# A change to a kernel

A Trainium2 kernel in raw Bass. Each change is traced through the code before it is run; then its result is given, and at the end why.

## The inputs

From the reference program:

~~~python
kernel_name = 'mk_decoder_preln_d4_seqx_r8_9bbc5f'
~~~

The reference program's inputs, by name, type and shape:

~~~text
x: float32 [8, 128, 128]
ctx_2048: float32 [8, 120, 256]
mask_BxS2_if0: int32 [8, 120]
mask_BxS2_ik0: int32 [8, 120]
L0_attn_W_Q: float32 [128, 128]
L0_attn_W_K: float32 [128, 128]
L0_attn_W_V: float32 [128, 128]
L0_attn_W_O: float32 [128, 128]
L0_xattn_W_in: float32 [128, 128]
L0_xattn_b_in: float32 [128]
L0_xattn_g_res: float32 [128]
L0_xattn_g_init: float32 [256]
L0_ffn_gate_w: float32 [128, 8]
L0_ffn_gate_b: float32 [8]
L0_ffn_w1: float32 [8, 128, 512]
L0_ffn_b1: float32 [8, 512]
L0_ffn_w2: float32 [8, 512, 128]
L0_ffn_b2: float32 [8, 128]
L1_attn_ln1_g: float32 [128]
L1_attn_ln1_b: float32 [128]
L1_attn_ln2_g: float32 [128]
L1_attn_ln2_b: float32 [128]
L1_attn_W1: float32 [128, 512]
L1_attn_b1: float32 [512]
L1_attn_W2: float32 [512, 128]
L1_attn_b2: float32 [128]
L1_xattn_b: float32 [1]
L1_ffn_router_w: float32 [8, 128]
L1_ffn_router_b: float32 [8]
L1_ffn_lang_w: float32 [4, 128]
L1_ffn_lang_b: float32 [4]
L1_ffn_w1: float32 [8, 128, 512]
L1_ffn_b1: float32 [8, 512]
L1_ffn_w2: float32 [8, 512, 128]
L1_ffn_b2: float32 [8, 128]
L2_attn_W_in: float32 [128, 512]
L2_attn_conv_w: float32 [4, 256, 256]
L2_attn_conv_b: float32 [256]
L2_attn_W_x: float32 [256, 96]
L2_attn_W_dt: float32 [64, 256]
L2_attn_b_dt: float32 [256]
L2_attn_A_log: float32 [256, 16]
L2_attn_D: float32 [256]
L2_attn_W_out: float32 [256, 128]
L2_xattn_Wq: float32 [128, 1024]
L2_xattn_Wkv: float32 [256, 2048]
L2_xattn_null_kv: float32 [2, 64]
L2_xattn_Wout: float32 [1024, 128]
L2_xattn_ln_scale: float32 [128]
L2_xattn_ln_bias: float32 [128]
L2_ffn_shared_w1: float32 [256, 128]
L2_ffn_shared_w2: float32 [128, 256]
L2_ffn_expert_w1: float32 [8, 256, 128]
L2_ffn_expert_w2: float32 [8, 128, 256]
L2_ffn_router_w: float32 [8, 128]
L2_ffn_ln_gamma: float32 [128]
L2_ffn_ln_beta: float32 [128]
L3_attn_w_qkv: float32 [128, 384]
L3_attn_w_out: float32 [128, 128]
L3_xattn_W_in: float32 [128, 128]
L3_xattn_b_in: float32 [128]
L3_xattn_g_res: float32 [128]
L3_xattn_g_init: float32 [256]
L3_ffn_Wg: float32 [128, 8]
L3_ffn_bg: float32 [8]
L3_ffn_W1: float32 [8, 128, 512]
L3_ffn_b1: float32 [8, 512]
L3_ffn_W2: float32 [8, 512, 128]
L3_ffn_b2: float32 [8, 128]
~~~

## The kernel

This version passes the check below. Parts that the changes do not touch are left out, as marked.

~~~python
from contextlib import ExitStack
import numpy as np
import concourse.bass as bass
from concourse import mybir
F32 = mybir.dt.float32
F32R = mybir.dt.float32r
BF16 = mybir.dt.bfloat16
I32 = mybir.dt.int32
U16 = mybir.dt.uint16
ACT = mybir.ActivationFunctionType
ALU = mybir.AluOpType
AX = mybir.AxisListType
P = 128
B, S, D = 8, 128, 128
TOK = B * S
M, CTX = 120, 256
LN_EPS = 1e-5
HALF = 512
DEPOOL_EPS = 0.001
NEG = -1e30
PT0, OB, MB = 4, 6, 7
class Signal:
    def __init__(self, sem):
        self.sem, self.total = sem, 0
    def take(self, count):
        base = self.total
        self.total += count
        return Share(self.sem, base)
class Share:
    def __init__(self, sem, base):
        self.sem, self.base = sem, base
    def upto(self, n):
        return self.sem, n + self.base
class Chain:
    def __init__(self, eng, sem):
        self.eng, self.sem, self.base, self.n = eng, sem, 0, 0
# ... lines 37 to 40 left out
    def settle(self):
        if self.i is None:
# ... lines 43 to 61 left out
class Norm:
    def __init__(self, k, src=None, again=False, eps=LN_EPS):
        self.k, self.src, self.again, self.eps = k, k.x if src is None else src, again, eps
# ... lines 65 to 67 left out
    def vector(self, dve, meanwhile=None):
# ... lines 69 to 75 left out
        if meanwhile is not None:
            meanwhile(dve)
        dve.wait_ge(*self.rstd_ready.upto(1))
        for b in range(B):
            dve.tensor_scalar(k.xn[:, b, :], self.src[:, b, :], k.mv[:, b, 0:1], k.rstd[:, b:b + 1],
# ... lines 81 to 86 left out
def token_stats(k, dve, src, bs):
    for b in bs:
        k.dchain.step(dve.bn_stats(k.bn[:, b, :], src[:, b, :]))
# ... lines 90 to 92 left out
class Turn:
# ... lines 94 to 97 left out
    def tensor(self, pe):
        k = self.k
        for b in range(B):
            pe.wait_ge(*self.norm.xn_ready.upto(b + 1))
# ... lines 102 to 112 stand in the diff
    def __init__(self, k, norm, turn, kind, setup=None):
        self.k, self.norm, self.turn, self.kind = k, norm, turn, kind
        self.setup = setup
        self.H = 8 if kind == "context" else 16
# ... lines 117 to 119 left out
        self.scale = 1.0 / np.sqrt(8.0) if kind in ("rope", "packed") else 1.0
        self.proj = kind in ("rope", "packed")
        self.v = k.ctx.rearrange("t (b n) -> t b n", b=B)[:, :, P:CTX] if kind == "context" else k.v_tok if self.proj else k.xn
        self.q_all = k.q_all if self.proj else k.xnT
        self.k_all = k.k_all if self.proj else k.ctxT[:, 0, :] if kind == "context" else k.xnT
# ... lines 125 to 157 left out
    def tensor(self, pe):
# ... lines 159 to 161 left out
        if self.setup:
            self.setup.tensor_counts(pe)
            k.arrived(pe, "masks")
# ... lines 165 to 194 left out
    def project_values(self, pe, wv):
        k = self.k
        for b in range(B):
            m = pe.matmul(k.ps[:, 6 + b // 4, b % 4 * P:(b % 4 + 1) * P], k.xnT[:, b * P:(b + 1) * P], wv,
# ... lines 199 to 201 left out
    def project_queries(self, pe, weights):
        k = self.k
        for h in range(2):
            for j, w in enumerate(weights):
# ... lines 206 to 208 left out
                pe.matmul(k.ps[:, bank, :], w, k.xnT[:, h * HALF:(h + 1) * HALF], start=True, stop=True)\
                    .then_inc(self.qk_done.sem, 1)
    def scores(self, pe, i, p, u):
# ... lines 212 to 225 left out
        for j, (q, kb) in enumerate(passes):
            m = pe.matmul(out, q[p][g, :], kb[p][g, 0:self.per, 0:self.T], start=not mask and j == 0, stop=j == 2)
        m.then_inc(self.s_done.sem, 1)
    def turn_weights(self, pe, i, p, u):
# ... lines 230 to 234 left out
        for j in range(self.per):
            t = pe.transpose(k.ps[0:self.T, PT0 + u % 2, j * P:(j + 1) * P],
                             k.p[p][:, u * self.per + j, 0:self.T], k.ident)
# ... lines 238 to 251 left out
    def out(self, pe, i, p):
# ... lines 253 to 258 left out
        else:
            y = pe.transpose(k.ps[:, MB, 0:P], k.oT, k.ident)
        y.then_inc(self.y_done.sem, 1)
    def vector(self, dve):
# ... lines 263 to 281 left out
        src = k.r if self.kind == "self" else k.x
        dve.wait_ge(*self.res_done.upto(B - 2))
        token_stats(k, dve, src, range(B - 2))
# ... lines 285 to 289 left out
        token_stats(k, dve, src, range(B - 2, B))
# ... lines 291 to 303 left out
    def keys(self, dve):
        k = self.k
        if self.kind == "packed":
            for h in range(2):
                dve.wait_ge(*self.qk_done.upto(2 * h + 2))
                dve.tensor_copy(k.k_all[:, h * HALF:(h + 1) * HALF], k.ps[:, 2 * h + 1, :])\
# ... lines 310 to 317 left out
        for h in range(2):
            for j in range(2):
                q = slice((2 * j) * HALF, (2 * j + 1) * HALF)
                r = slice((2 * j + 1) * HALF, (2 * j + 2) * HALF)
# ... lines 322 to 326 left out
    def maxima(self, dve, i, p, u):
# ... lines 328 to 330 left out
        src = k.ps[:, u, :].rearrange("q (h t) -> q h t", t=P)[:, 0:self.per, 0:self.T]
        c.link(dve.tensor_reduce(k.mx[p][:, hs], src, AX.X, ALU.max))
        dve.tensor_scalar(k.nmx[p][:, hs], k.mx[p][:, hs], -self.scale, None, ALU.mult)\
            .then_inc(self.max_ready.sem, 1)
    def turned_weights(self, dve, i, p, u):
# ... lines 336 to 340 left out
        dve.tensor_copy(k.pT[0][0:self.T, :, :].rearrange("t h q -> t (h q)")[:, 0:n],
                        k.ps[0:self.T, PT0, 0:n]).then_inc(self.ptv_ready.sem, 1)
# ... lines 343 to 348 left out
    def residual(self, dve, i, p):
        k = self.k
        b = 2 * i + p
        base, dst = (k.xn, k.r) if self.kind == "self" else (k.x, k.x)
        dve.wait_ge(*self.y_done.upto(b))
        dve.tensor_tensor(dst[:, b - 1, :], base[:, b - 1, :], k.ps[:, MB, 0:P], ALU.add).then_inc(self.res_done.sem, 1)
# ... lines 355 to 422 left out
    def values_of(self, pool, i, p):
# ... lines 424 to 427 left out
        dst = strided(flat[0:self.T, :], self.H, P + self.dh, self.dh)
        src = self.v[0:self.T, bass.ds(b, 1), :].rearrange("t o (h d) -> t (o h) d", d=self.dh)
        pool.tensor_copy(dst, src).then_inc(self.vb_ready.sem, 1)
# ... lines 431 to 436 left out
    def scalar(self, act):
        if self.kind == "packed":
            self.queries(act)
        if self.proj:
            self.values(act)
        if self.setup:
            self.setup.scalar_index(act)
        if self.setup:
            self.setup.scalar_counts(act)
        for u in range(4):
            self.weights(act, 0, 0, u)
        def sequence(i, p):
            first, last, nxt = self.place(i, p)
            for u in range(4):
                if u % 2:
                    self.turned_weights_odd(act, i, p, u)
                if not last:
                    self.weights(act, *nxt, u)
            self.outputs(act, i, p)
        self.each(act, sequence, self.setup.scalar_second if self.setup else None)
# ... lines 457 to 462 left out
    def queries(self, act):
        k = self.k
        for h in range(2):
            act.wait_ge(*self.qk_done.upto(2 * h + 1))
            act.activation(k.q_all[:, h * HALF:(h + 1) * HALF], k.ps[:, 2 * h, :], ACT.Copy).then_inc(self.q_ready.sem, 1)
    def weights(self, act, i, p, u):
# ... lines 469 to 473 left out
        for j in range(self.per):
            h = u * self.per + j
            e = act.activation(k.p[p][:, h, 0:self.T], k.ps[:, u, j * P:j * P + self.T], ACT.Exp,
                               bias=k.nmx[p][:, h:h + 1], scale=float(self.scale))
        e.then_inc(self.p_ready.sem, 1)
    def turned_weights_odd(self, act, i, p, u):
# ... lines 480 to 484 left out
        act.activation(k.pT[1][0:self.T, :, :].rearrange("t h q -> t (h q)")[:, 0:n],
                       k.ps[0:self.T, PT0 + 1, 0:n], ACT.Copy).then_inc(self.pta_ready.sem, 1)
    def outputs(self, act, i, p):
# ... lines 488 to 491 left out
        act.activation(k.oT, k.ps[:, OB, 0:P], ACT.Copy).then_inc(self.oT_ready.sem, 1)
class Experts:
# ... lines 494 to 571 left out
    def biases(self, pe):
        k = self.k
        pe.wait_ge(*self.w_ready.upto(1))
        pe.transpose(k.ps[0:64, 7, 0:P], k.w[:, :], k.ident).then_inc(self.w_turned.sem, 1)
# ... lines 576 to 621 left out
    def scalar(self, act):
        k = self.k
        if self.kind == "gelu":
            self.exponentials(act, 0, k.lang)
        if self.kind == "gate":
            self.exponentials(act, 0, k.logit)
        if self.kind == "dense":
            self.hidden(act, 0, [1])
        else:
            if self.kind == "bit":
                self.hidden(act, 0, ["shared"], late=0)
            if self.b2:
                self.hidden(act, 0, [0, 1], late=1 if self.kind == "gelu" else None)
                act.wait_ge(*self.w_turned.upto(1))
                act.activation(k.wT_small, k.ps[0:64, 7, 0:P], ACT.Copy).then_inc(self.wT_ready.sem, 1)
            with act.Fori(1 if self.b2 else 0, 4) as i:
                self.hidden(act, i, [0, 1])
    def exponentials(self, act, r, arg):
        act.wait_ge(*self.l_ready.upto(r + 1))
        act.activation(arg[:, :, :], arg[:, :, :], ACT.Exp, scale=-1.0 if self.kind == "gate" else 1.0)\
            .then_inc(self.e_ready.sem, 1)
    def hidden(self, act, i, ps, late=None):
        k = self.k
        for p in ps:
            for h in range(2):
                n = self.item(i, p, h)
                act.wait_ge(*self.o_done.upto(n - 1))
                for c in range(self.nf):
                    act.wait_ge(*self.h_done.upto(self.nf * n + c + 1))
                    bias, scale = 0.0, 1.0
                    if p == "shared":
                        scale = k.bit_scale[:, c:c + 1]
                    elif self.kind == "bit":
                        scale = k.bit_scale[:, bass.ds((2 * i + p) * 2 + (2 + c) if h == 0 else i * 4 + (2 * p + 2 + c), 1)]
                    elif self.kind == "dense":
                        bias = k.cols[:, k.col["dense_b1"] + c:k.col["dense_b1"] + c + 1]
                    else:
                        j = k.col[self.kind + "_b1"] + c
                        bias = k.cols[:, bass.ds((2 * i + p) * 4 + j if h == 0 else i * 8 + (4 * p + j), 1)]
                    act.activation(k.hT[h][:, c, :], k.ps[:, c, :], self.func, bias=bias, scale=scale)\
                        .then_inc(self.h_ready.sem, 1)
                if late is not None and (p, h) == (ps[0], 0):
                    self.exponentials(act, late, k.logit)
    def vector(self, dve, stats=True, between=()):
# ... lines 666 to 668 left out
        for h in range(2):
            dve.wait_ge(*self.turn.xT_ready.upto(h + 1))
            self.split(dve, k.xnT, self.x_high, self.x_low, h * HALF).then_inc(self.x_split.sem, 1)
# ... lines 672 to 706 left out
    def split(self, dve, v, high, low, at):
        cols = slice(at, at + HALF)
# ... lines 709 to 732 left out
    def route(self, dve):
# ... lines 734 to 741 left out
        if self.kind == "gate":
# ... lines 743 to 789 left out
class Depool:
    def __init__(self, k, norm, turn, w_inT, setup=None):
        self.k, self.norm, self.turn, self.w_inT, self.setup = k, norm, turn, w_inT, setup
        self.bank = 2 if setup else 0
        self.y_done = k.sig["dp_y_done"].take(2)
    def tensor(self, pe):
        k = self.k
        for h in range(2):
# ... lines 798 to 802 left out
            else:
                pe.wait_ge(*k.pooled_ready.upto(h + 1))
                pe.matmul(k.ps[:, self.bank + h, :], k.ident, k.pooled3[:, 4 * h:4 * h + 4, :].rearrange("p b d -> p (b d)"),
                          start=True, stop=True)
        self.turn.tensor(pe)
        for b in range(B):
            pe.wait_ge(*self.turn.xT_ready.upto(b // 4 + 1))
            m = pe.matmul(k.ps[:, self.bank + b // 4, b % 4 * P:(b % 4 + 1) * P], k.xnT[:, b * P:(b + 1) * P], self.w_inT,
# ... lines 811 to 820 left out
class AfterNorm:
    def __init__(self, k, gain, bias, eps=LN_EPS):
        self.k, self.gain, self.bias, self.eps = k, gain, bias, eps
        self.var_ready = k.sig["var_ready"].take(1)
        self.rstd_ready = k.sig["rstd_ready"].take(1)
        self.bias_in = k.sig["an_bias_in"].take(1)
    def pool(self, pool):
        k = self.k
        pool.tensor_tensor(k.x[:, :, :], k.x[:, :, :], bcast(self.bias, 1, B), ALU.add).then_inc(self.bias_in.sem, 1)
# ... lines 830 to 845 left out
class DenseStart:
    def __init__(self, k, norm):
        self.k, self.norm = k, norm
        self.ready = k.sig["dense_start"].take(1)
# ... lines 850 to 856 left out
        dve.wait_ge(*self.ready.upto(1))
class Mamba:
    N, K, C = 16, 4, 2
    def __init__(self, k, norm, turn):
# ... lines 861 to 870 stand in the diff
        self.dl_done = t("dl_done", 2)
        self.dl_ready = t("dl_ready", 2)
        self.bc_done = t("bc_done", 2)
        self.bc_ready = t("bc_ready", 1)
# ... lines 875 to 889 left out
        self.yg_ready = t("yg_ready", 2)
        self.out_done = t("out_done", 2)
    def tensor(self, pe, beside):
        k = self.k
# ... lines 894 to 911 stand in the diff
        for c in range(2):
            for h in range(2):
                pe.wait_ge(*self.dl_ready.upto(h + 1))
                pe.matmul(k.ps[:, 2 * c + h, :], k.mb_wdt[:, c * P:(c + 1) * P], k.dlT[:, h * HALF:(h + 1) * HALF],
                          start=True, stop=True).then_inc(self.dt_done.sem, 1)
        self.narrow(pe, 6, k.wx3, 96, self.bc_done)
        pe.wait_ge(*self.bc_ready.upto(1))
        for bank in range(4, 8):
            pe.matmul(k.ps[:, bank, :], k.ident, k.zeros, start=True, stop=False)
        pe.wait_ge(*self.z_ready.upto(2))
        self.spread(pe, 0)
        with pe.Fori(0, self.N // 2 - 1) as i:
# ... lines 924 to 932 left out
        for b in range(B):
            for c in range(2):
                m = pe.matmul(k.ps[:, b // 4, b % 4 * P:(b % 4 + 1) * P], k.yg[:, c, b * P:(b + 1) * P],
                              k.mb_wout[:, c, :], start=c == 0, stop=c == 1)
            if b % 4 == 3:
# ... lines 938 to 943 stand in the diff
            for c in range(2):
                m = pe.matmul(k.ps[0:rows, bank + h, :], w[:, c, :], k.u[:, c, h * HALF:(h + 1) * HALF],
                              start=c == 0, stop=c == 1)
            m.then_inc(done.sem, 1)
    def spread(self, pe, n):
        k = self.k
        pe.wait_ge(*self.dbu_done.upto(2 * n))
        for h in range(2):
            m = pe.matmul(k.ps[:, h, :], k.sel[:, bass.ts(n, P)], k.bc3[:, h * HALF:(h + 1) * HALF],
# ... lines 953 to 955 left out
        for h in range(2):
            m = pe.matmul(k.ps[:, 2 + h, :], k.sel[:, bass.ts(n + self.N, P)], k.bc3[:, h * HALF:(h + 1) * HALF],
                          start=True, stop=True)
        m.then_inc(self.c_done.sem, 1)
    def sum_up(self, pe, n, last):
        k = self.k
        for c in range(2):
            pe.wait_ge(*self.sc_ready[c].upto(n + 1))
            for h in range(2):
                m = pe.matmul(k.ps[:, 4 + 2 * c + h, :], k.ident, k.sC[c][:, h * HALF:(h + 1) * HALF],
                              start=False, stop=last)
# ... lines 967 to 989 stand in the diff
                .then_inc(self.dl_ready.sem, 1)
        k.arrived(act, "mamba")
        act.activation(k.a_exp[:, :, :], k.a_log[:, :, :], ACT.Exp).then_inc(self.a_exp.sem, 1)
# ... lines 993 to 996 left out
        act.activation(k.bc3[0:96, :], k.ps[0:96, 6:8, :].rearrange("p a n -> p (a n)"), ACT.Copy)\
            .then_inc(self.bc_rounded.sem, 1)
        k.achain.settle()
        for c in range(2):
            act.activation(k.sp[:, c, :], k.sp[:, c, :], ACT.Ln, bias=k.one_col).then_inc(self.lg_ready.sem, 1)
        with act.Fori(0, self.N // 2) as i:
            for q in range(2):
                n = 2 * i + q
                for c in range(2):
                    act.wait_ge(*self.scanned[c].upto(n))
                    act.wait_ge(*self.started.upto(1))
                    act.activation(k.s_lasts[:, c, bass.ds(n, 1), :].rearrange("p o b -> p (o b)"), self.last_of(c), ACT.Copy)
                    act.activation(k.dA[c][:, :, 1:S], k.delta[:, c, :].rearrange("p (b t) -> p b t", t=S)[:, :, 1:S],
                                   ACT.Exp, scale=k.a_neg[:, bass.ds(n + 16 * c, 1)]).then_inc(self.dA_ready[c].sem, 1)
                    if c == 0:
                        act.wait_ge(*self.c_done.upto(n + 1))
                        act.wait_ge(*self.sc_ready[1].upto(n - 1))
                        act.activation(k.cb[q][:, :], k.ps[:, 2:4, :].rearrange("p a n -> p (a n)"), ACT.Copy)\
                            .then_inc(self.c_ready.sem, 1)
        for c in range(2):
            act.wait_ge(*self.scanned[c].upto(self.N))
            act.activation(k.s_lasts[:, c, self.N, :], self.last_of(c), ACT.Copy).then_inc(self.lasts_ready.sem, 1)
    def last_of(self, c):
        return self.k.s[c][:, :].rearrange("p (b t) -> p b t", t=S)[:, :, S - 1]
    def vector(self, dve):
# ... lines 1022 to 1032 left out
        src = k.ps[:, 6:8, :].rearrange("p a n -> p (a n)")
        c_.link(dve.tensor_tensor(k.rest[:, :], src[0:96, :], k.bc3[0:96, :], ALU.subtract))
# ... lines 1035 to 1061 left out
        for c in range(2):
# ... lines 1063 to 1070 left out
            dve.wait_ge(*self.gate_ready.upto(4))
            dve.tensor_tensor(k.yg[:, c, :], k.yg[:, c, :], k.gate[:, c, :], ALU.mult).then_inc(self.yg_ready.sem, 1)
        for h in range(2):
            dve.wait_ge(*self.out_done.upto(h + 1))
            c_.link(dve.tensor_tensor(k.x[:, 4 * h:4 * h + 4, :], k.x[:, 4 * h:4 * h + 4, :],
                                      k.ps[:, h, :].rearrange("s (b d) -> s b d", d=D), ALU.add))
# ... lines 1077 to 1089 stand in the diff
                for c in range(2):
                    pool.wait_ge(*self.scanned[c].upto(n + 1))
                    pool.wait_ge(*self.c_ready.upto(n + 1))
                    pool.wait_ge(*self.y_done[c].upto(n))
                    pool.tensor_tensor(k.sC[c][:, :], k.s[c][:, :], k.cb[q][:, :], ALU.mult)\
                        .then_inc(self.sc_ready[c].sem, 1)
class WideCross:
    H, DH, T = 16, 64, M + 1
# ... lines 1098 to 1127 left out
    def pool(self, pool):
        k = self.k
        pool.wait_ge(*self.turn.xT_ready.upto(2))
        k.arrived(pool, "null_k")
# ... lines 1132 to 1150 left out
    def tensor(self, pe):
# ... lines 1152 to 1159 left out
        k.arrived(pe, "null_v")
# ... lines 1161 to 1191 left out
    def first_keys(self, pe, h):
        k = self.k
        k.arrived(pe, "wide_cross")
# ... lines 1195 to 1199 left out
    def queries(self, pe, n, h, bank=SHARED):
# ... lines 1201 to 1203 left out
        for j in range(4):
            c = 4 * h + j
            m = pe.matmul(k.ps[:, bank, j * P:(j + 1) * P], k.wq[:, c * P:(c + 1) * P], k.xnT[:, bass.ts(n, P)],
# ... lines 1207 to 1226 left out
    def project_values(self, pe, h, bank):
        k = self.k
        for e in range(2):
            m = pe.matmul(k.ps[0:M, bank, :], k.cT[:, e, :], k.wkv[:, e, 1024 + h * HALF:1024 + (h + 1) * HALF],
# ... lines 1231 to 1243 left out
    def turn_weights(self, pe, b, u):
# ... lines 1245 to 1248 left out
        for j in range(4):
            t = pe.transpose(k.ps[0:self.T, PT0 + u % 2, j * P:(j + 1) * P], k.p[0][:, 4 * u + j, 0:self.T], k.ident)
# ... lines 1251 to 1309 left out
    def maxima(self, dve, n, u):
# ... lines 1311 to 1313 left out
        src = k.ps[:, u, :].rearrange("q (h t) -> q h t", t=P)[:, :, 0:self.T]
        k.dchain.link(dve.tensor_reduce(k.mx[0][:, hs], src, AX.X, ALU.max))
# ... lines 1316 to 1322 left out
    def turned_even(self, dve, b, u):
# ... lines 1324 to 1327 left out
        dve.tensor_copy(k.pT[0][0:self.T, :, :].rearrange("t h q -> t (h q)"), k.ps[0:self.T, PT0, :])\
# ... lines 1329 to 1339 left out
    def scalar(self, act):
        for u in range(4):
            self.weights(act, 0, u)
        with act.Fori(0, B - 1) as b:
            self.turned_odd(act, b, 1)
            self.keys_in(act, b + 1, 0)
            self.outputs(act, b, 0)
            self.weights(act, b + 1, 0)
            self.turned_odd(act, b, 3)
            self.keys_in(act, b + 1, 1)
            self.weights(act, b + 1, 1)
            self.values_in(act, b + 1, 0)
            self.outputs(act, b, 1)
            self.weights(act, b + 1, 2)
            self.values_in(act, b + 1, 1)
            self.weights(act, b + 1, 3)
        last = B - 1
        self.turned_odd(act, last, 1)
        self.outputs(act, last, 0)
        self.turned_odd(act, last, 3)
        self.outputs(act, last, 1)
    def keys_in(self, act, n, h, bank=SHARED):
        k = self.k
        act.wait_ge(*self.k_done.upto(2 * n + h + 1))
        act.activation(k.kT[:, 4 * h:4 * h + 4, 0:M], k.ps[:, bank, :].rearrange("p (c t) -> p c t", t=P)[:, :, 0:M],
                       ACT.Copy).then_inc(self.k_ready.sem, 1)
    def values_in(self, act, n, h, bank=SHARED):
        k = self.k
        act.wait_ge(*self.v_done.upto(2 * n + h + 1))
        act.activation(k.wv[0:M, h * HALF:(h + 1) * HALF], k.ps[0:M, bank, :], ACT.Copy).then_inc(self.v_ready.sem, 1)
    def weights(self, act, n, u):
        k = self.k
        act.wait_ge(*self.max_ready.upto(4 * n + u + 1))
        for j in range(4):
            h = 4 * u + j
            e = act.activation(k.p[0][:, h, 0:self.T], k.ps[:, u, j * P:j * P + self.T], ACT.Exp,
                               bias=k.nmx[0][:, h:h + 1], scale=0.125)
# ... lines 1377 to 1419 left out
class Setup:
# ... lines 1421 to 1448 left out
    def tensor_first(self, pe):
        k = self.k
        k.arrived(pe, "first")
        k.arrived(pe, "l0")
        for j in range(6):
            t = pe.transpose(k.ps[:, PT0 + j // 4, j % 4 * P:(j % 4 + 1) * P], k.w_raw[:, j, :], k.ident)
# ... lines 1455 to 1457 left out
    def tensor_index(self, pe):
        k = self.k
        pe.wait_ge(*self.idx_ready.upto(1))
        pe.transpose(k.ps[0:M, 1, 0:B], k.idx[0:B, :], k.ident[0:B, 0:B]).then_inc(self.idx_turned.sem, 1)
        pe.wait_ge(*self.idxT_ready.upto(1))
        pe.wait_ge(*self.flipped.upto(1))
    def scalar_first(self, act):
        k = self.k
        for j in range(2):
            act.wait_ge(*self.w_turned.upto(j + 1))
            n = 4 - 2 * j
            act.activation(k.wT[:, 4 * j:4 * j + n, :].rearrange("p j e -> p (j e)"), k.ps[:, PT0 + j, 0:n * P],
                           ACT.Copy).then_inc(self.w_ready.sem, 1)
    def scalar_index(self, act):
        k = self.k
        act.wait_ge(*self.idx_turned.upto(1))
        act.activation(k.idxT[0:M, :], k.ps[0:M, 1, 0:B], ACT.Copy).then_inc(self.idxT_ready.sem, 1)
    def vector_first(self, dve):
        k, c = self.k, self.k.dchain
        dve.wait_ge(*self.w_ready.upto(1))
        for j in range(2):
            src = k.wT[:, j, :].rearrange("p (h j) -> p h j", j=8)
            dst = k.w_flip[:, j, :].rearrange("p (h j) -> p h j", j=8)
            c.step(dve.tensor_scalar(dst[:, :, 0:4], src[:, :, 4:8], -1.0, None, ALU.mult))
            t = dve.tensor_copy(dst[:, :, 4:8], src[:, :, 0:4])
            c.step(t) if j == 0 else t.then_inc(self.flipped.sem, 1)
        k.arrived(dve, "lens")
# ... lines 1485 to 1489 left out
        k.arrived(dve, "ctx")
# ... lines 1491 to 1499 left out
    def tensor_counts(self, pe):
        k = self.k
        k.arrived(pe, "rows")
        pe.transpose(k.ps[:, 0, 0:NROWS], k.rows[0:NROWS, :], k.ident[0:NROWS, 0:NROWS]).then_inc(self.small_turned.sem, 1)
        k.arrived(pe, "routers")
        pe.transpose(k.ps[:, 6, 0:20], k.router_rows[0:20, :], k.ident[0:20, 0:20]).then_inc(self.small_turned.sem, 1)
# ... lines 1506 to 1509 left out
        k.arrived(pe, "pool_consts")
# ... lines 1511 to 1514 left out
    def scalar_counts(self, act):
        k = self.k
        act.wait_ge(*self.small_turned.upto(1))
        act.activation(k.cols[:, :], k.ps[:, 0, 0:NROWS], ACT.Copy).then_inc(self.small_ready.sem, 1)
        act.wait_ge(*self.small_turned.upto(2))
        act.activation(k.routerT[:, :], k.ps[:, 6, 0:20], ACT.Copy).then_inc(self.small_ready.sem, 1)
    def vector_counts(self, dve):
        k, c = self.k, self.k.dchain
        k.arrived(dve, "pool_consts")
# ... lines 1524 to 1543 left out
    def tensor_second(self, pe):
        k = self.k
        k.arrived(pe, "ctx")
        for b in range(B):
            for c in range(2):
# ... lines 1549 to 1551 left out
                t = pe.transpose(k.ps[:, j // 4 % 2, j % 4 * P:j % 4 * P + M],
                                 k.ctx[0:M, b * CTX + c * P:b * CTX + (c + 1) * P], k.ident[0:M, 0:M])
# ... lines 1554 to 1556 left out
        for b in range(B):
            t = pe.transpose(k.ps[0:M, 2 + b // 4, b % 4 * P:(b % 4 + 1) * P], k.pick[:, b, :], k.ident)
# ... lines 1559 to 1578 left out
    def scalar_second(self, act):
        k = self.k
        for j in range(4):
            act.wait_ge(*self.ctx_turned.upto(j + 1))
            src = k.ps[:, j % 2, :].rearrange("p (b c t) -> p c b t", b=2, c=2)[:, :, :, 0:M]
            dst = k.ctxT[:, :, 2 * j * M:2 * (j + 1) * M].rearrange("p c (b t) -> p c b t", t=M)
            for c in range(2):
                t = act.activation(dst[:, c], src[:, c], ACT.Copy)
            t.then_inc(self.ctxT_ready.sem, 1)
        for h in range(2):
            act.wait_ge(*self.pick_turned.upto(h + 1))
            act.activation(k.pickT[0:M, h * HALF:(h + 1) * HALF], k.ps[0:M, 2 + h, :], ACT.Copy)\
                .then_inc(self.pickT_ready.sem, 1)
    def scalar_third(self, act):
        k = self.k
        for h in range(2):
            act.wait_ge(*self.pooled_done.upto(h + 1))
            act.activation(k.pooled3[:, 4 * h:4 * h + 4, :].rearrange("p b d -> p (b d)"), k.ps[:, h, :], ACT.Copy)\
# ... lines 1597 to 1601 left out
    def filtered(self, dve, patches, gain, bias, ready):
        k, c = self.k, self.k.dchain
        k.arrived(dve, "wide")
        four = lambda v: v[0:M].rearrange("p (b d) -> p b d", d=D)
        for h in range(2):
            dve.wait_ge(*self.spread_done.upto(h + 1))
            c.step(dve.tensor_tensor(four(patches[:, h * HALF:(h + 1) * HALF]), four(k.ps[:, h, :]),
                                     bcast(k.wide[gain][0:M], 1, 4), ALU.mult))
        c.settle()
        dve.tensor_tensor(four(patches), four(patches), bcast(k.wide[bias][0:M], 1, B), ALU.add).then_inc(ready.sem, 1)
    def vector_mask(self, dve):
        k, c = self.k, self.k.dchain
        k.arrived(dve, "keys")
# ... lines 1615 to 1618 left out
class BitWeights:
# ... lines 1620 to 1626 left out
    def vector(self, dve):
        k, c = self.k, self.k.dchain
        k.arrived(dve, "bit")
        for j, (raw, n, width) in enumerate(((k.bit_raw1, 18, P), (k.bit_raw2, 9, 2 * P))):
# ... lines 1631 to 1635 left out
    def pool(self, pool):
        k, c = self.k, self.k.pchain
        pool.wait_ge(*self.scale_ready.upto(1))
        for j, (raw, n, width) in enumerate(((k.bit_raw1, 18, P), (k.bit_raw2, 9, 2 * P))):
            for t in range(n):
                q = slice(18 * j + t, 18 * j + t + 1)
                scale, times = (k.bit_scale[:, q], ALU.mult) if j else (1.0, ALU.mult)
                c.step(pool.tensor_scalar(k.bit_up[:, 0:width], raw[:, t, :], k.bit_half[:, q], scale, ALU.is_gt, times))
                c.link(pool.tensor_scalar(k.bit_down[:, 0:width], raw[:, t, :], k.bit_mhalf[:, q], scale, ALU.is_lt, times))
# ... lines 1645 to 1649 left out
    def tensor(self, pe):
        k = self.k
        pe.wait_ge(*self.rounded.upto(1))
        for e in range(9):
            if e >= 2:
                pe.wait_ge(*self.in_sbuf.upto(e - 1))
            for c in range(2):
                pe.transpose(k.ps[:, e % 2, c * P:(c + 1) * P], k.bit_raw1[:, 2 * e + c, :], k.ident)
            for c in range(2):
                t = pe.transpose(k.ps[:, e % 2, (2 + c) * P:(3 + c) * P], k.bit_raw2[:, e, c * P:(c + 1) * P], k.ident)
            t.then_inc(self.turned.sem, 1)
    def scalar(self, act):
        k = self.k
        for e in range(9):
            act.wait_ge(*self.turned.upto(e + 1))
            act.activation(k.bit_w1T[:, e * 256:(e + 1) * 256], k.ps[:, e % 2, 0:256], ACT.Copy)
            act.activation(k.bit_w2T[:, e * 256:(e + 1) * 256], k.ps[:, e % 2, 256:512], ACT.Copy)\
                .then_inc(self.in_sbuf.sem, 1)
# ... lines 1668 to 1670 left out
    def take(self, *shape, dtype=F32):
        n = int(np.prod(shape))
        words = n if dtype == F32 else (n + 1) // 2
        v = self.tensor[:, self.at:self.at + words]
        if dtype == BF16:
            v = v.bitcast(BF16)
        self.at += (words + 7) // 8 * 8
        self.most = max(self.most, self.at)
        assert self.at <= self.tensor.shape[1], (self.at, self.tensor.shape)
        if len(shape) == 2:
            v = v.rearrange("p (a b) -> p a b", a=shape[0])
        elif len(shape) == 3:
            v = v.rearrange("p (a b c) -> p a b c", a=shape[0], b=shape[1])
        return v
    def rewind(self, at):
        self.at = at
class Kit:
    def arrived(self, eng, group):
        eng.wait_ge(self.loads[group], 16 * LOADS[group])
SIGNALS = """at_vb_ready at_rec_ready at_pn_ready at_vp_done at_qk_done at_turned_qk at_q_ready wc_clear var_ready rstd_ready
# ... lines 1691 to 1697 stand in the diff
wc_q_done wc_k_done wc_k_ready wc_av_done wc_o_ready wc_cT_ready wc_v_done wc_q_ready wc_v_ready su_w_turned
su_w_ready su_flipped su_small_turned su_small_ready su_idx_ready su_idx_turned su_idxT_ready su_edges_ready
su_count_done su_edge_ready su_plug_done su_plug_ready su_pick_ready su_pick_turned su_pickT_ready su_ctx_turned
# ... lines 1701 to 1712 left out
WORK_WORDS = 14848
KEEP_WORDS = 53200 - WORK_WORDS - ROUNDED_WORDS
PRESETS = 6
def decoder(nc, a, out):
    ctx = ExitStack()
    with ctx:
# ... lines 1719 to 1730 left out
        keep = Arena(ctx.enter_context(nc.sbuf_tensor("keep", [P, KEEP_WORDS], F32)))
        work = Arena(ctx.enter_context(nc.sbuf_tensor("work", [P, WORK_WORDS], F32)))
        k.ps = ctx.enter_context(nc.psum_tensor("banks", [P, 8, HALF], F32))
        early = keep.take(3 * P + 6)
        k.ident, k.cosT, k.sinT = (early[:, j * P:(j + 1) * P] for j in range(3))
# ... lines 1736 to 1742 left out
        k.xnT = keep.take(TOK)
# ... lines 1744 to 1750 left out
        k.router = {"relu": gates[:, 0, :], "gate": gates[:, 1, :], "gelu": k.routerT[:, 0:12], "bit": k.routerT[:, 12:20]}
        wide = keep.take(len(WIDE), D)
        k.wide = {n: wide[:, j, :] for j, n in enumerate(WIDE)}
        k.ln1_g, k.ln1_b, k.dense_b2 = k.wide["ln1_g"], k.wide["ln1_b"], k.wide["dense_b2"]
        bias = keep.take(36)
        k.router_b = {"relu": bias[:, 0:8], "gelu": bias[:, 8:16], "gate": bias[:, 16:24], "bit": bias[:, 28:36]}
        k.lang_b = bias[:, 24:28]
# ... lines 1758 to 1762 left out
        k.b2_blocks = {n: blocks[0:64, j, :] for j, n in enumerate(("relu", "gelu", "gate"))}
# ... lines 1764 to 1767 left out
        k.mb_win, k.mb_conv, k.mb_wx, k.wx3 = keep.take(4 * P), keep.take(8, 2 * P), keep.take(2, 96), keep.take(2, 96)
# ... lines 1769 to 1772 left out
        k.w1 = [keep.take(HALF) for _ in range(2)]
# ... lines 1774 to 1780 left out
        k.bit_w1T, parts = rounded.take(9 * 256), rounded.take(4 * HALF)
# ... lines 1782 to 1786 left out
        k.w1_high, k.w1_low = ([parts[:, (2 * j + p) * HALF:(2 * j + p + 1) * HALF] for p in range(2)] for j in range(2))
        k.x_parts, k.bit_x_parts = ([v[:, j * TOK:(j + 1) * TOK] for j in range(2)] for v in (k.bit_w1T, parts))
        k.p = [work.take(16, P) for _ in range(2)]
        k.pT = [work.take(4, P) for _ in range(2)]
        k.mx, k.nmx = ([work.take(16) for _ in range(2)] for _ in range(2))
        k.total, k.rec = ([work.take(16) for _ in range(2)] for _ in range(2))
        at = work.at
        k.terms = [v.rearrange("p h t -> p (h t)") for v in k.p]
        k.q_all, k.k_all, k.v_tok = work.take(TOK), work.take(TOK), work.take(B, D)
        k.oT = work.take(P)
        late = work.take(3 * P)
        k.upto_here, k.iota, k.filter = (late[:, j * P:(j + 1) * P] for j in range(3))
        k.idxT, k.edge, k.plug = work.take(B), work.take(B), work.take(B)
        k.ctx_mv, k.ctx_ms = work.take(B, 2), work.take(B)
# ... lines 1801 to 1811 left out
        after_attention = work.at
        k.v_block = [work.take(16, P) for _ in range(2)]
        work.rewind(after_attention)
        k.hT = [work.take(4, HALF) for _ in range(2)]
        work.rewind(0)
        k.more, k.same, k.rank, k.wT_route = work.take(B, 8, 8), work.take(B, 8, 8), work.take(B, 8), work.take(P)
        k.bit_up, k.bit_down = work.take(2 * P), work.take(2 * P)
        work.rewind(at)
        k.cT, k.qT, k.woT = work.take(2, M), work.take(8, P), work.take(8, P)
        work.rewind(0)
        k.gate, k.u = work.take(2, TOK), work.take(2, TOK)
        k.delta, k.du, k_sC = work.take(2, TOK), work.take(2, TOK), work.take(2, TOK)
        at = work.at
        k.sp, s2 = work.take(2, TOK), work.take(2, TOK)
        end = work.at
# ... lines 1827 to 1833 stand in the diff
        k.yg, k.dbu = k.du, [k.sp[:, c, :] for c in range(2)]
        k.s, k.sC = [s2[:, c, :] for c in range(2)], [k_sC[:, c, :] for c in range(2)]
# ... lines 1836 to 1841 stand in the diff
        bits = BitWeights(k)
        n0 = Norm(k)
        t0 = Turn(k, n0)
        l0_attn = Attention(k, n0, t0, "rope", setup)
# ... lines 1846 to 1854 left out
        n4 = Norm(k, src=k.r)
# ... lines 1856 to 1866 left out
        t8 = Turn(k, n8)
        l2_mamba = Mamba(k, n8, t8)
# ... lines 1869 to 1883 left out
        l3_ffn = Experts(k, n14, t14, "gate")
# ... lines 1885 to 1890 left out
        def _(sp):
            issued = dict.fromkeys(LOADS, 0)
            def load(group, dst, src):
                sp.dma_start(dst, src).then_inc(k.loads[group], 16)
# ... lines 1895 to 1899 left out
            for j, name in enumerate(("L0_attn_W_Q", "L0_attn_W_K", "L0_attn_W_V", "L0_attn_W_O", "L0_xattn_W_in",
# ... lines 1901 to 1921 left out
            for at, n, name in ((0, 8, "L0_ffn_gate_b"), (8, 8, "L1_ffn_router_b"), (16, 8, "L3_ffn_bg"),
                                (24, 4, "L1_ffn_lang_b")):
                load("wide", bias[:, at:at + n], on_all(a[name]))
# ... lines 1925 to 1932 left out
            for j, name in enumerate(("L0_ffn_b2", "L1_ffn_b2", "L3_ffn_b2")):
# ... lines 1934 to 1944 left out
            load("mamba", k.mb_win, a["L2_attn_W_in"])
            load("mamba", k.mb_conv, a["L2_attn_conv_w"].rearrange("k (c p) o -> p (k c) o", p=P))
            load("mamba", k.mb_wx, a["L2_attn_W_x"].rearrange("(c p) f -> p c f", p=P))
            load("mamba", k.mb_wdt, a["L2_attn_W_dt"])
            load("mamba", k.mb_wout, a["L2_attn_W_out"].rearrange("(c p) d -> p c d", p=P))
            load("mamba", k.a_log, a["L2_attn_A_log"].rearrange("(c p) n -> p c n", p=P))
# ... lines 1951 to 1969 left out
        def _(pe):
# ... lines 1971 to 1978 left out
            k.arrived(pe, "gates")
            l0_ffn.tensor(pe)
            t3.tensor(pe)
# ... lines 1982 to 1987 stand in the diff
            t7.tensor(pe)
            l1_ffn.tensor(pe)
            bits.tensor(pe)
            t8.tensor(pe)
            l2_mamba.tensor(pe, l2_cross)
# ... lines 1993 to 1997 left out
            k.arrived(pe, "l3")
# ... lines 1999 to 2003 left out
        def _(dve):
# ... lines 2005 to 2007 left out
            k.arrived(dve, "x")
# ... lines 2009 to 2015 left out
            k.arrived(dve, "wide")
            k.arrived(dve, "lower")
# ... lines 2018 to 2028 left out
            l2_mamba.vector(dve)
# ... lines 2030 to 2041 left out
        def _(act):
# ... lines 2043 to 2049 left out
            t1.scalar(act, scale=col("g_res0"))
            setup.scalar_third(act)
            t2.scalar(act)
            l0_ffn.scalar(act)
            t3.scalar(act)
# ... lines 2055 to 2066 stand in the diff
            l2_cross.scalar(act)
            t11.scalar(act, scale=col("gamma"), bias=col("beta"))
            l2_ffn.scalar(act)
            t12.scalar(act)
            l3_attn.scalar(act)
            t13.scalar(act, scale=col("g_res3"))
# ... lines 2073 to 2075 left out
        def _(pool):
            k.pchain = Chain(pool, chains[2])
            credit(pool, "pool")
            for v, value in ((k.minus_half, -0.5), (k.ones, 1.0), (k.key_row, 0.0), (bias[:, 28:36], 0.0),
# ... lines 2080 to 2096 left out
            l2_mamba.pool(pool)
# ... lines 2098 to 2119 left out
~~~

## The check

Each version is built for the chip and then run in the instruction-level simulator with its race detector on. The run must end, and the outputs must be finite and agree with the reference within bounds. A version can fail by a data race, a semaphore race, a deadlock, NaN or inf, wrong values, a read of memory that it has not written, or a refusal by the build. The simulator fills memory that was never written with NaN and refuses most reads of bytes that still belong to an earlier tile.

## Change 1, to the kernel above

~~~diff
--- before.py
+++ after.py
@@ -102,11 +102,13 @@
             t = pe.transpose(k.ps[:, PT0 + b // 4, b % 4 * P:(b % 4 + 1) * P], k.xn[:, b, :], k.ident)
             if b % 4 == 3:
                 t.then_inc(self.turned.sem, 1)
-    def scalar(self, act, scale=1.0, bias=0.0):
+    def scalar(self, act, scale=1.0, bias=0.0, padded=None):
         k = self.k
         for h in range(2):
             act.wait_ge(*self.turned.upto(h + 1))
-            act.activation(k.xnT[:, h * HALF:(h + 1) * HALF], k.ps[:, PT0 + h, :], ACT.Identity,
+            dst = k.xnT[:, h * HALF:(h + 1) * HALF] if padded is None else padded[:, 4 * h:4 * h + 4, 3:3 + P]
+            src = k.ps[:, PT0 + h, :] if padded is None else k.ps[:, PT0 + h, :].rearrange("p (b t) -> p b t", t=P)
+            act.activation(dst, src, ACT.Identity,
                            scale=scale, bias=bias).then_inc(self.xT_ready.sem, 1)
 class Attention:
     UNITS = 4
@@ -861,10 +863,13 @@
         self.k, self.norm, self.turn = k, norm, turn
         sig = k.sig
         t = lambda name, n: sig["mb_" + name].take(n)
+        self.win_turned = t("win_turned", 1)
+        self.winT_ready = t("winT_ready", 1)
+        self.taps_done = t("taps_done", 2)
+        self.taps_ready = t("taps_ready", 2)
         self.pad_ready = t("pad_ready", 1)
         self.started = t("started", 1)
-        self.in_done = t("in_done", 8)
-        self.u_in = t("u_in", 4)
+        self.in_done = t("in_done", 4)
         self.gate_ready = t("gate_ready", 4)
         self.conv_done = t("conv_done", 4)
         self.u_ready = t("u_ready", 4)
@@ -894,18 +899,19 @@
         pe.wait_ge(*self.turn.xT_ready.upto(2))
         k.arrived(pe, "mamba")
         k.arrived(pe, "selectors")
-        for c in range(4):
-            for h in range(2):
-                pe.matmul(k.ps[:, 2 * c + h, :], k.mb_win[:, c * P:(c + 1) * P], k.xnT[:, h * HALF:(h + 1) * HALF],
-                          start=True, stop=True).then_inc(self.in_done.sem, 1)
-        pe.wait_ge(*self.u_in.upto(4))
         pe.wait_ge(*self.pad_ready.upto(1))
+        pe.wait_ge(*self.taps_ready.upto(2))
         for o in range(2):
             for h in range(2):
-                for n, (tap, c) in enumerate((tap, c) for tap in range(self.K) for c in range(2)):
-                    m = pe.matmul(k.ps[:, 2 * o + h, :], k.mb_conv[:, 2 * tap + c, o * P:(o + 1) * P],
-                                  k.upad[:, c, 4 * h:4 * h + 4, tap:tap + P], start=n == 0, stop=n == 2 * self.K - 1)
+                for tap in range(self.K):
+                    m = pe.matmul(k.ps[:, 2 * o + h, :], k.mb_taps[:, tap, o * P:(o + 1) * P],
+                                  k.xpad[:, 4 * h:4 * h + 4, tap:tap + P], start=tap == 0, stop=tap == self.K - 1)
                 m.then_inc(self.conv_done.sem, 1)
+        for c in range(2):
+            for h in range(2):
+                pe.matmul(k.ps[:, 4 + 2 * c + h, :], k.mb_win[:, (2 + c) * P:(3 + c) * P],
+                          k.xpad[:, 4 * h:4 * h + 4, self.K - 1:self.K - 1 + P],
+                          start=True, stop=True).then_inc(self.in_done.sem, 1)
         pe.wait_ge(*self.gate_ready.upto(4))
         pe.wait_ge(*self.u_ready.upto(4))
         self.narrow(pe, 4, k.mb_wx[:, :, 0:64], 64, self.dl_done)
@@ -938,6 +944,28 @@
                 m.then_inc(self.out_done.sem, 1)
         beside.first_keys(pe, 1)
         beside.first_values(pe)
+    def tensor_taps(self, pe):
+        k = self.k
+        k.arrived(pe, "mamba")
+        for c in range(2):
+            t = pe.transpose(k.ps[:, 6, c * P:(c + 1) * P], k.mb_win[:, c * P:(c + 1) * P], k.ident)
+        t.then_inc(self.win_turned.sem, 1)
+        pe.wait_ge(*self.winT_ready.upto(1))
+        for j in range(2):
+            for c in range(2):
+                m = pe.matmul(k.ps[:, 6 + j, :].rearrange("p (a o) -> p a o", a=2), k.mb_winT[:, c, :],
+                              k.mb_conv[:, 4 * j:4 * j + 4, :].rearrange("p (a c) o -> p c a o", c=2)[:, c],
+                              start=c == 0, stop=c == 1)
+            m.then_inc(self.taps_done.sem, 1)
+    def scalar_taps(self, act):
+        k = self.k
+        act.wait_ge(*self.win_turned.upto(1))
+        act.activation(k.mb_winT, k.ps[:, 6, 0:2 * P].rearrange("p (c d) -> p c d", c=2), ACT.Copy)\
+            .then_inc(self.winT_ready.sem, 1)
+        act.wait_ge(*self.taps_done.upto(2))
+        for j in range(2):
+            act.activation(k.mb_taps[:, 2 * j:2 * j + 2, :], k.ps[:, 6 + j, :].rearrange("p (a o) -> p a o", a=2), ACT.Copy)\
+                .then_inc(self.taps_ready.sem, 1)
     def narrow(self, pe, bank, w, rows, done):
         k = self.k
         for h in range(2):
@@ -967,23 +995,17 @@
             m.then_inc(self.y_done[c].sem, 1)
     def scalar(self, act):
         k = self.k
-        for c in range(2):
-            for h in range(2):
-                act.wait_ge(*self.in_done.upto(2 * c + h + 1))
-                act.activation(k.upad[:, c, 4 * h:4 * h + 4, self.K - 1:self.K - 1 + P],
-                               k.ps[:, 2 * c + h, :].rearrange("p (b t) -> p b t", t=P), ACT.Copy)\
-                    .then_inc(self.u_in.sem, 1)
-        for c in range(2):
-            for h in range(2):
-                act.wait_ge(*self.in_done.upto(4 + 2 * c + h + 1))
-                act.activation(k.gate[:, c, h * HALF:(h + 1) * HALF], k.ps[:, 4 + 2 * c + h, :], ACT.Silu)\
-                    .then_inc(self.gate_ready.sem, 1)
         for o in range(2):
             for h in range(2):
                 act.wait_ge(*self.conv_done.upto(2 * o + h + 1))
                 j = k.col["conv_b"] + o
                 act.activation(k.u[:, o, h * HALF:(h + 1) * HALF], k.ps[:, 2 * o + h, :], ACT.Silu,
                                bias=k.cols[:, j:j + 1]).then_inc(self.u_ready.sem, 1)
+        for c in range(2):
+            for h in range(2):
+                act.wait_ge(*self.in_done.upto(2 * c + h + 1))
+                act.activation(k.gate[:, c, h * HALF:(h + 1) * HALF], k.ps[:, 4 + 2 * c + h, :], ACT.Silu)\
+                    .then_inc(self.gate_ready.sem, 1)
         for h in range(2):
             act.wait_ge(*self.dl_done.upto(h + 1))
             act.activation(k.dlT[:, h * HALF:(h + 1) * HALF], k.ps[0:64, 4 + h, :], ACT.Copy)\
@@ -1077,13 +1099,12 @@
             token_stats(k, dve, k.x, range(4 * h, 4 * h + 4))
     def pool(self, pool):
         k = self.k
+        pool.memset(k.xpad[:, :, 0:self.K - 1], 0.0).then_inc(self.pad_ready.sem, 1)
         pool.wait_ge(*self.turn.xT_ready.upto(2))
         k.arrived(pool, "mamba")
         for j in range(3):
             pool.tensor_copy(k.wx3[:, :, 32 * j:32 * j + 32], k.mb_wx[:, :, 64:96])
         pool.memset(k.zeros, 0.0)
-        pool.memset(k.upad[:, 0, :, 0:self.K - 1], 0.0)
-        pool.memset(k.upad[:, 1, :, 0:self.K - 1], 0.0).then_inc(self.pad_ready.sem, 1)
         with pool.Fori(0, self.N // 2) as i:
             for q in range(2):
                 n = 2 * i + q
@@ -1691,7 +1712,7 @@
 xn_ready x_turned xnT_ready at_kv_ready at_v_ready at_s_done at_max_ready at_p_ready at_pt_done at_ptv_ready
 at_pta_ready at_av_even at_av_odd at_oT_ready at_y_done at_res_done ff_h_done ff_h_ready ff_o_done ff_acc_done
 ff_router_done ff_w_ready ff_w_turned ff_wT_ready ff_b2_done ff_l_ready ff_e_ready ff_x_split ff_w1_split0
-ff_w1_split1 dp_y_done an_bias_in dense_start mb_in_done mb_u_in mb_gate_ready mb_conv_done mb_u_ready
+ff_w1_split1 dp_y_done an_bias_in dense_start mb_in_done mb_win_turned mb_winT_ready mb_taps_done mb_taps_ready mb_gate_ready mb_conv_done mb_u_ready
 mb_dl_done mb_dl_ready mb_bc_done mb_bc_ready mb_bc_rounded mb_dt_done mb_z_ready mb_lg_ready mb_du_ready
 mb_a_exp mb_started mb_pad_ready mb_b_done mb_c_done mb_c_ready mb_dA_ready0 mb_dA_ready1 mb_dbu_done
 mb_scanned0 mb_scanned1 mb_sc_ready0 mb_sc_ready1 mb_y_done0 mb_y_done1 mb_lasts_ready mb_yg_ready mb_out_done
@@ -1827,7 +1848,7 @@
         work.rewind(at)
         k.kT, k.wv = work.take(8, M + 1), work.take(16 * 64)
         work.rewind(at)
-        k.upad = work.take(2, 8, 131)
+        k.xpad = work.take(8, 131)
         work.rewind(end)
         k.bc3 = work.take(TOK, dtype=BF16)[0:96, :]
         k.dA = [k.u[:, c, :].rearrange("p (b t) -> p b t", t=S) for c in range(2)]
@@ -1836,6 +1857,8 @@
         k.dlT, k.rest = s2[0:64, 0, :], s2[0:96, 1, :]
         k.cb = [k.xnT, k.r[:, :, :].rearrange("p b d -> p (b d)")]
         k.zeros = k.cb[1][:, 0:HALF]
+        k.mb_taps = k.mb_conv.rearrange("p n o -> p (n o)")[:, 0:4 * 2 * P].rearrange("p (n o) -> p n o", n=4)
+        k.mb_winT = k.p[0][:, 0:2, :]
         k.s_lasts = k.w1[0][:, 0:2 * 17 * B].rearrange("p (c n b) -> p c n b", c=2, b=B)
         k.wT_small = k.wT_route[0:64, :]
         setup = Setup(k)
@@ -1982,6 +2005,7 @@
             l1_attn.tensor(pe)
             t4.tensor(pe)
             l1_dense.tensor(pe)
+            l2_mamba.tensor_taps(pe)
             t6.tensor(pe)
             pe.wait_ge(*setup.keyrow.upto(1))
             l1_cross.tensor(pe)
@@ -2055,12 +2079,13 @@
             l1_attn.scalar(act)
             t4.scalar(act, scale=col("ln1_g"), bias=col("ln1_b"))
             l1_dense.scalar(act)
+            l2_mamba.scalar_taps(act)
             t6.scalar(act, scale=1.0 / np.sqrt(16.0))
             l1_cross.scalar(act)
             t7.scalar(act)
             l1_ffn.scalar(act)
             bits.scalar(act)
-            t8.scalar(act)
+            t8.scalar(act, padded=k.xpad)
             l2_mamba.scalar(act)
             l2_cross.scalar_first(act)
             t9.scalar(act)
~~~

### Trace

1. Hunks in order.
- `Turn.scalar` gains `padded`, which sends ACT's result to `padded[:, 4h:4h+4, 3:131]`.
- `Mamba.__init__`: four new signals, `in_done` 8 to 4, `u_in` gone.
- `Mamba.tensor`: the convolution reads `k.xpad` with `k.mb_taps` into banks 0-3; the gate projection follows into banks 4-7.
- New `tensor_taps` and `scalar_taps`: banks 6 and 7, `mb_winT`, `mb_taps`.
- `Mamba.scalar`: `upad` copies removed, u before gate.
- `pool`: pad memset moved above the `xT_ready` wait.
- `SIGNALS` updated; `upad` (2,8,131) becomes `xpad` (8,131); two aliases added.
- Calls: taps after `l1_dense` on PE and ACT; `t8.scalar(act, padded=k.xpad)`.

2. Is the algebra the same? Formerly u = W_in^T x for channels 0-255, copied without bias, then convolved over padded u. The transpose puts `mb_win[:, c*P:(c+1)*P]` (d by e) as (e by d) in bank 6 columns 0-255. A matmul computes lhsT.T @ rhs (the Trainium skill's TensorE page), so lhsT = `mb_winT[:, c, :]` gives sum over e of W_in[d,e]·conv[e,o], output d by o. Zero x gives zero u, so padding x by three zeros is equal to padding u.

3. Tap indices. `mb_conv[:, 4j:4j+4, :]` under `(a c)` with c=2 gives rows 4j+2a+c = 2·tap+c for tap 2j+a. For j=0: taps 0, 1; j=1: taps 2, 3. Two runs of 256 fill 512 columns, one bank. ACT copies bank 6+j to `mb_taps[:, 2j:2j+2]`. The convolution takes tap 0..3 at `xpad[..., tap:tap+P]`, ending at column 131, inside the width. The gate reads columns 3 to 131, the unshifted x, with `mb_win` blocks 2 and 3. Values agree.

4. Accumulation. Bank 6 gets `start=c == 0` then c=1, bank 7 likewise; no two groups are open in one bank. The convolution starts on tap 0 and stops on tap 3, per bank 2o+h. Each gate matmul starts and stops alone. Shapes: 4x128 moving elements against 512 outputs, one bank.

5. Does `mb_taps` overwrite `mb_conv` under its readers? It covers words 0-1023 of 2048. ACT holds at `taps_done.upto(2)`; the j=1 increment is on the last matmul, and matmuls complete in program order. All reads have ended. The load was ordered earlier by `k.arrived(pe, "mamba")` and the chain through `win_turned`. PE waits `taps_ready.upto(2)` before reading. No later reader of `mb_conv` is printed.

6. Bank 6 reuse inside the taps: transposes signal `win_turned`, ACT reads and signals `winT_ready`, PE waits for that before writing bank 6 again. Afterwards ACT reads banks 6 and 7; do later PE writers wait? `t6.tensor` uses banks 4 and 5. `l1_cross` reaches MB and OB after `t6.scalar`, which comes later on ACT's FIFO, and its scores need `xT_ready`. That closes the outgoing side.

7. Incoming side: is anyone still reading banks 6 or 7 when PE starts the first transpose? The printed wait is only `arrived(pe, "mamba")`. `l1_dense` hidden products sit in banks `c`; its output banks are in left-out lines. `biases` transposes into bank 7 while expert output is under way, which points to outputs in other banks, probably 4 and 5, but no printed line states the dense output bank. The attention's reads of 6 and 7 precede `t4`. This remains a residual doubt, without a printed fault.

8. `mb_winT` is `k.p[0][:, 0:2, :]`, work words 0-255. Earlier users are the first-pass weights of `l1_attn`, whose results feed the normed x that `t4` and `l1_dense` consume. The next printed writers are `l1_cross.weights` on ACT, behind scores that PE issues after the tap matmuls, and `more` in routing of `l1_ffn`. Could `k.terms[0]` be written by the dense block on DVE? Its use is left out. The dense block runs `self.hidden(act, 0, [1])`, with p=1; if terms go by p it would be slot 1. Nothing printed shows a conflict.

9. Where does `xpad` lie? gate, u, delta, du and sC take 5·2048 words, so `at` is 10240 and `xpad` fills 10240-11287, inside `sp`. `hT` starts at `after_attention`, at least 8880, and must fit in 14848 with 4096 words, so it begins at most at 10752. `xpad` therefore overlaps `hT`, used by `l1_ffn`.

10. The moved memset: `pool.memset(k.xpad[:, :, 0:self.K - 1], 0.0)` now runs before `pool.wait_ge(*self.turn.xT_ready.upto(2))`. Could it write while PE of `l1_ffn` reads `hT`? That depends on Pool's previous instruction. `n8.vector` waits `rstd_ready`. The ACT listing runs `l1_ffn.scalar`, `bits.scalar`, `t8.scalar` with no norm call; PE cannot produce rstd, and Pool owns `k.minus_half`. So Pool is the evident producer, by inference. It must do so before `l2_mamba.pool`, since that method then waits on `xT_ready`, which needs `xn`, which needs rstd. The rstd needs the variance of the finished x, hence every `l1_ffn` output matmul. The memset sits behind that on Pool. Is the Pool cross-core caveat met? It concerns one core overtaking another; here a core that has the memset has passed the same semaphore wait held by the preceding rstd instruction. The call's lines are left out; the dependency stands on DVE's wait.

11. ACT's write of `xpad` columns 3-130 follows `turned`, itself behind `xn_ready` and so behind `hT`'s reads. Memset columns 0-2 are disjoint, and PE waits both `pad_ready` and `xT_ready.upto(2)`. Every byte read is written.

12. Next owner of these words is `sp`, after `dt_done`. PE issues those matmuls after waiting `gate_ready.upto(4)` and `u_ready.upto(4)`, thus after all `xpad` reads. `kT` and `wv` come later still.

13. Waits for the removed block: `u_in` loses both increments and wait. `in_done` counts 4; ACT waits 2c+h+1 = 1..4. Banks 4 and 5 hold t8's transposes, released by `xT_ready`. ACT takes u first, PE conv first: no cycle. `narrow` on bank 4 waits for `gate_ready.upto(4)`. Leftover `xnT` readers: only `cb[0]`, which ACT writes before Pool reads it.

14. Deadlock through the early `arrived(pe, "mamba")`? It holds if SP's earlier loads do not wait on later work; the printed loads carry no wait, but 1934-1943 are left out. In the taps, ACT and PE alternate, and both come after `l1_dense` on each queue. Semaphores grow by three net; the names are all in `SIGNALS`.

15. Weighing: the riskiest access is the early memset over `hT`, closed by `dve.wait_ge(*self.rstd_ready.upto(1))` together with Pool being rstd's producer. Remaining doubts are dense readers of banks 6 and 7 (a race) and of `p[0]`. No printed line gives a fault, so the version is expected to pass.

Verdict before the run: it passes the check (chance of passing: 78 in 100).

### Result

The version failed with a data race.

~~~text
RaceCondition: Single-core race (core 0)
READ(keep) without proper synchronization with prior op WRITE(keep) which is Pool instruction #358, but this READ is only synchronized with Pool instructions through #357.
Prior Instruction I-9830 :  PL TensorCopy wait:S[ld_mamba]>=96 out=[dt.float32@keep_set+23984:[[33488, 128], [96, 2], [1, 32]]] in=[dt.float32@keep_set+23856:[[33488, 128], [96, 2], [1, 32]]] 
Current Instruction I-2475 :  PE Matmult out=[dt.float32@banks_set+3072:[[4096, 96], [1, 512]]] in=[dt.float32@work_set+2048:[[14848, 128], [1, 512]], dt.float32@keep_set+23984:[[33488, 128], [1, 96]]] start_tensor_calc=True stop_tensor_calc=False tile_size=(128, 128) tile_position=(0, 0) 
~~~

## Trying a fix

The prior op, Pool #358 (I-9830), is the j = 0 `tensor_copy` into `k.wx3` at keep word 23984: its source 23856 is `mb_wx` at 23792 plus 64. The current one, I-2475, is the matmul of `self.narrow(pe, 6, k.wx3, 96, self.bc_done)` on bank 6 (3072 = 6·512). PE's cover ends at #357, the `xpad` memset with `pad_ready`. Before the change that increment sat on Pool's last setup memset, so it also published the three copies and `k.zeros`. Change 1 moved it ahead of them. `k.zeros`, read by PE's four identity matmuls, has the same gap. One Pool completion after all four writes, awaited before `narrow`, is needed. Putting the pad memset last again supplies it through PE's existing `pad_ready` wait, without another signal.

~~~diff
--- before.py
+++ after.py
@@ -1100,5 +1100,4 @@
     def pool(self, pool):
         k = self.k
-        pool.memset(k.xpad[:, :, 0:self.K - 1], 0.0).then_inc(self.pad_ready.sem, 1)
         pool.wait_ge(*self.turn.xT_ready.upto(2))
         k.arrived(pool, "mamba")
@@ -1106,4 +1105,5 @@
             pool.tensor_copy(k.wx3[:, :, 32 * j:32 * j + 32], k.mb_wx[:, :, 64:96])
         pool.memset(k.zeros, 0.0)
+        pool.memset(k.xpad[:, :, 0:self.K - 1], 0.0).then_inc(self.pad_ready.sem, 1)
         with pool.Fori(0, self.N // 2) as i:
             for q in range(2):
~~~

PE's `pad_ready` wait now covers the copies, `k.zeros` and the padding, before the convolution and therefore before both later reads. The count stays 1 and no space changes. Pool waits only for `xT_ready` and the load, neither of which needs `pad_ready`, so no cycle arises. ACT's columns 3-130 stay disjoint from the memset's 0-2. The remaining risk is a second fault further on, in left-out readers of `mb_conv` or in the scan. Chance of passing: 91 in 100.

The patched version passed the check.

The pass confirms that the reported read is now ordered; the patched version was not run on a chip. One completion after all four writes is enough, but it is not the only form that orders them: the copies need a completion that PE awaits before `narrow`, and `k.zeros` could have a later one that PE awaits before the identity matmuls. The patch cures the fault for `k.wx3`, and `k.zeros` gets the same cover, though no run tested that alone. It gives up the early pad memset, so the convolution again waits for the copies and `k.zeros`, which it does not read. Another place is the increment alone, moved onto the `k.zeros` memset with the pad memset left early; that was not run.

## Why change 1 failed

The rule comes from the Trainium skill's architecture page and the run's message: engines run in parallel unless a semaphore orders them. A wait on a compute instruction's increment covers its engine's compute work up to the instruction that carries it, and nothing that its engine does later. Before the change, PE's one wait on `pad_ready` protected the `k.wx3` copies and `k.zeros` as well as the padding. The result on the chip could be wrong, because PE may read stale `wx3`. PE has much work in between, so the copies may usually finish first (not run).

The trace in hindsight. The trace missed the fault, and step 15's "No printed line gives a fault" is false: the diff prints the moved increment. Step 10 asked only whether the moved memset comes too early for `hT`. Step 11 treated `pad_ready` as a guard for columns 0 to 2: "PE waits both `pad_ready` and `xT_ready.upto(2)`". Step 13 listed the waits of the removed block but followed only `u_in` and `in_done`, not the `pad_ready` increment taken away from after the `zeros` memset in `pool`.

It was assumed without checking that `pad_ready` protected only the padding. Asking which printed PE wait orders the `k.wx3` copies and `k.zeros` would have found none: PE waits for `bc_ready` only after `narrow`, and no printed line ties it to Pool.

Step 15 also closed the early memset with `dve.wait_ge(*self.rstd_ready.upto(1))` and Pool as the producer of rstd, which step 10 had only inferred and no printed line shows. The patched version puts the pad memset back behind the `xT_ready` wait, so its pass says nothing of the early place that step 10 weighed. The doubts of step 15 about banks 6 and 7 and `p[0]` concern lines that the patched version leaves as they were, and its run reported no race there.

To carry over. When a change moves a semaphore increment earlier on its engine, list every write and read that the old increment followed and the new one does not, and find, for each, what now orders the conflicting accesses on other engines.
